# A change to a kernel

A Trainium2 kernel in raw Bass for eight cores. Each change is traced through the code before it is run; then its result is given, and at the end why.

## The inputs

From the reference program:

~~~python
kernel_name = 'mk_seq_postln_d1_jaxref_1024_1702a1'
def setup_inputs(seed: int = 0):
    np.random.seed(seed)
    _w = jnp.asarray
    def _L0_attn_setup():
        import jax, jax.numpy as jnp
        import numpy as np
        NUM_HEADS = 16
        key = jax.random.key(seed)
        ks = jax.random.split(key, 5)
        B, L, D = (2, 2048, 1024)
        x = jax.random.normal(ks[0], (B, L, D), dtype=jnp.float32)
        s = 1.0 / np.sqrt(D)
        Wqkv_w = jax.random.normal(ks[1], (3 * D, D), dtype=jnp.float32) * s
        Wqkv_b = jax.random.normal(ks[2], (3 * D,), dtype=jnp.float32) * 0.01
        out_w = jax.random.normal(ks[3], (D, D), dtype=jnp.float32) * s
        out_b = jax.random.normal(ks[4], (D,), dtype=jnp.float32) * 0.01
        return {'x': x, 'Wqkv_w': Wqkv_w, 'Wqkv_b': Wqkv_b, 'out_w': out_w, 'out_b': out_b}
    _L0_attn_in = _L0_attn_setup()
    def _L0_ffn_setup():
        import jax, jax.numpy as jnp
        import numpy as np
        DIM = 1024
        HIDDEN = 3072
        SCALE = 1.0 / 127.0
        def _dequant(w_int, dtype):
            return w_int.astype(dtype) * jnp.asarray(SCALE, dtype)
        key = jax.random.key(seed)
        k_x, k_g, k_u, k_d = jax.random.split(key, 4)
        x = jax.random.normal(k_x, (4, 2048, DIM), dtype=jnp.float32)
        w_gate = jax.random.randint(k_g, (HIDDEN, DIM), -127, 128, dtype=jnp.int32)
        w_up = jax.random.randint(k_u, (HIDDEN, DIM), -127, 128, dtype=jnp.int32)
        w_down = jax.random.randint(k_d, (DIM, HIDDEN), -127, 128, dtype=jnp.int32)
        return {'x': x, 'w_gate': w_gate, 'w_up': w_up, 'w_down': w_down}
    _L0_ffn_in = _L0_ffn_setup()
    _d = {
        "L0_attn_x": _L0_attn_in["x"],
        "L0_attn_Wqkv_w": _L0_attn_in["Wqkv_w"],
        "L0_attn_Wqkv_b": _L0_attn_in["Wqkv_b"],
        "L0_attn_out_w": _L0_attn_in["out_w"],
        "L0_attn_out_b": _L0_attn_in["out_b"],
        "L0_ffn_w_gate": _L0_ffn_in["w_gate"],
        "L0_ffn_w_up": _L0_ffn_in["w_up"],
        "L0_ffn_w_down": _L0_ffn_in["w_down"],
    }
    _x0 = _d["L0_attn_x"]
    _d["L0_attn_x"] = jax.random.normal(jax.random.fold_in(jax.random.key(seed), 1), (16, 2048, 1024), dtype=_x0.dtype)
    del _x0
    return _d
~~~

## The kernel

This version passes the check below.

~~~python
import contextlib
import numpy as np
import concourse.bass as bass
import concourse.mybir as mybir
from concourse.bass_utils import run_bass_kernel_spmd
F32 = mybir.dt.float32
BF16 = mybir.dt.bfloat16
I32 = mybir.dt.int32
AF = mybir.ActivationFunctionType
ALU = mybir.AluOpType
P = 128
D = 1024
DC = D // P
H3 = 3072
H3C = H3 // P
HEADS = 16
L = 2048
SEQS = 2
CHUNKS = SEQS * L // P
TILES = CHUNKS // 4
SCALE_K = 0.125
SQ = 1.0 / 127.0
EPS = 1e-5
SC, YO, ST = 2, 5, 7
SEMAPHORES = (
    "const", "cols", "vb", "ob", "wo0", "wo1", "xf0", "xf1", "xr0", "xr1", "tm0", "tm1", "fm0", "fm1",
    "xs0", "xs1", "xs2", "xs3", "wqa0", "wqa1", "wqa2", "wqa3", "wqb0", "wqb1", "wqb2", "wqb3", "wv0", "wv1",
    "cv2", "cv3", "cv4", "cv5", "cvd",
    "pair0", "pair1", "pair2", "pair3", "pair4", "pair5",
    "wd0", "wd1", "wd2", "wd3", "wd4", "wd5", "wd6",
    "lf0", "lf1", "lt0", "lt1", "lt2", "lt3", "out0", "out1", "out2",
    "proj", "aev", "dev", "kscale", "sc", "mask", "y", "yev", "S", "Sev", "kz", "kl", "ktev",
    "op", "xob", "res", "sq", "mean", "var", "sqrt", "rstd", "ln", "x1y",
    "g", "u", "silu", "h", "dn", "last",
)
def at_slot(h):
    return 8 * (h // 8) + 4 * (h % 2) + (h % 8) // 2
def s_evacs(G):
    return 2 * (G - G // 16)
GROUPS = 24 * TILES
def slot_of(N):
    return (N - 18) // 6 - 1, (N - 18) % 6
def bank_of(N):
    if N < 8:
        return N
    if N < 18:
        return (N + 1) % 2
    G, k = slot_of(N)
    par = G % 2
    return 1 - par if k in (2, 4) else par
def score_bank(G):
    return 1 - bank_of(18 + 6 * G)
def by_act(N):
    return N % 24 < 16 and N % 2 == 0
def evacuated(N):
    if N >= GROUPS:
        return ("h" if N % 2 else "silu"), (N - GROUPS) // 2 + 1
    T, idx = N // 24, N % 24
    if by_act(N):
        return "aev", 8 * T + idx // 2 + 1
    return "dev", 16 * T + (idx // 2 + 1 if idx < 16 else idx - 7)
def bank_free(N):
    if N < 18:
        return evacuated({8: 1, 9: 0}.get(N, N - 2))
    G, k = slot_of(N)
    if k == 1:
        return evacuated(N - 1)
    if k == 2 and G + 1 < CHUNKS:
        return "mask", 2 * (G + 1) + 1
    return evacuated(N - 3 if k == 2 else N - 2)
def gu_bank(f, hc):
    if f == 0 and hc < 12:
        return bank_of(GROUPS + 2 * hc)
    return 4 * (f % 2) + 2 * (hc % 2)
def up_bank(f, hc):
    if f == 0 and hc < 12:
        return bank_of(GROUPS + 2 * hc + 1)
    return gu_bank(f, hc) + 1
def dn_bank(f, cc):
    side = f % 2 if cc >= 2 else 1 - f % 2
    return 4 * side + 2 * (cc % 2)
WD_LOADS = [(0, 4), (4, 8), (8, 12), (12, 16), (16, 19), (19, 21), (21, 24)]
WD_OF = [i for i, (a, b) in enumerate(WD_LOADS) for _ in range(a, b)]
def build_core_program():
    nc = bass.Bass("TRN2", target_bir_lowering=False, dynamic_dma_scratch_size=8192)
    x_h = nc.dram_tensor("x", [SEQS * L, D], F32, kind="ExternalInput").ap()
    xT_h = nc.dram_tensor("xT", [TILES, P, DC, 512], F32, kind="ExternalInput").ap()
    wqa_h = nc.dram_tensor("wqa", [4, P, 2048], F32, kind="ExternalInput").ap()
    wqb_h = nc.dram_tensor("wqb", [4, P, DC * 256], F32, kind="ExternalInput").ap()
    wv_h = nc.dram_tensor("wv", [2, P, DC * 512], F32, kind="ExternalInput").ap()
    cols_h = nc.dram_tensor("cols", [P, 16], F32, kind="ExternalInput").ap()
    vb_h = nc.dram_tensor("vb", [1, D], F32, kind="ExternalInput").ap()
    wo_h = nc.dram_tensor("wo", [2, P, DC * 512], F32, kind="ExternalInput").ap()
    ob_h = nc.dram_tensor("ob", [1, D], F32, kind="ExternalInput").ap()
    wgu_h = nc.dram_tensor("wgu", [6, P, 8192], I32, kind="ExternalInput").ap()
    wd_h = nc.dram_tensor("wd", [P, H3C * D], I32, kind="ExternalInput").ap()
    out_h = nc.dram_tensor("out", [SEQS * L, D], F32, kind="ExternalOutput").ap()
    wgu_scr = nc.dram_tensor("wgu_scr", [4, P, 8192], BF16, kind="Internal").ap()
    wd_scr = nc.dram_tensor("wd_scr", [P, H3C * D], BF16, kind="Internal").ap()
    x1t_scr = nc.dram_tensor("x1t_scr", [CHUNKS, P, D], BF16, kind="Internal").ap()
    x1y_scr = nc.dram_tensor("x1y_scr", [CHUNKS * 4, 32, 4, 256], BF16, kind="Internal").ap()
    probe = nc.alloc_sbuf_tensor("_base_probe", [P, 4], F32)
    top = [nc.lookup_mloc(probe).addr]
    def put(name, shape, dtype, offset):
        return nc.alloc_sbuf_tensor_at(name, shape, dtype, offset=offset)
    def at(name, shape, dtype):
        o = (top[0] + 63) // 64 * 64
        n = 1
        for s in shape[1:]:
            n *= s
        top[0] = o + n * mybir.dt.size(dtype)
        return put(name, shape, dtype, o), o
    wqa, base = at("wqa_bf", [P, DC, 8, P], BF16)
    wqb, _ = at("wqb_bf", [P, 4, DC, 256], BF16)
    wv, _ = at("wv_bf", [P, 2, DC, 512], BF16)
    pairs = [None, None]
    pairs += [put("wgu%d" % j, [P, 2, DC, 512], BF16, base + 16384 * (j - 2)) for j in (2, 3, 4)]
    pairs[0], _ = at("wgu0", [P, 2, DC, 512], BF16)
    pairs[1], _ = at("wgu1", [P, 2, DC, 512], BF16)
    wo, base = at("wo_bf", [P, 2, DC, 512], BF16)
    pairs.append(put("wgu5", [P, 2, DC, 512], BF16, base))
    qk0, h_base = at("qk0", [P, 16, 512], BF16)
    v0, _ = at("v0", [P, 4, D], BF16)
    h_fm = put("h_fm", [P, H3C, 512], BF16, h_base)
    v1, wd_base = at("v1", [P, 4, D], BF16)
    qk1, _ = at("qk1", [P, 16, 512], BF16)
    at_sb, _ = at("at_sb", [P, HEADS, P], BF16)
    k_tm, _ = at("k_tm", [P, D], BF16)
    kz, _ = at("kz", [P, D], BF16)
    kl, _ = at("kl", [P, 2, 4, 256], BF16)
    y_fm, _ = at("y_fm", [P, DC, P], BF16)
    x1y, _ = at("x1y", [P, 2, D], BF16)
    S_sb, _ = at("S_sb", [P, DC, P], BF16)
    vb_bc, _ = at("vb_bc", [P, D], BF16)
    ob_bc, _ = at("ob_bc", [P, D], BF16)
    top[0] = wd_base + H3C * D * 2
    wd = put("wd_bf", [P, H3C, D], BF16, wd_base)
    qk, v = (qk0, qk1), (v0, v1)
    x_fm, base = at("x_fm", [P, 2, DC, 512], BF16)
    x1_fm = put("x1_fm", [P, 2, 16, DC, 32], BF16, base)
    h1f, _ = at("h1f", [P, 3, D], F32)
    xr, base = at("xr", [P, 2, D], F32)
    x1_in = put("x1_in", [P, 4, D], BF16, base)
    x1_tm, _ = at("x1_tm", [P, 2, D], BF16)
    silu_s, _ = at("silu_s", [P, 2, 512], BF16)
    sqs, _ = at("sqs", [P, D], BF16)
    mask, _ = at("mask", [P, P], BF16)
    cols, _ = at("cols_sb", [P, 16], F32)
    ones, _ = at("ones", [1, P], BF16)
    zeros, _ = at("zeros", [1, 512], BF16)
    eps, _ = at("eps", [P, 1], F32)
    stats, _ = at("stats", [P, 3, 8], F32)
    assert top[0] <= 229376, top[0]
    ps = nc.alloc_psum_tensor("ps", [P, 8, 512], F32)
    mask4 = mask[:].unsqueeze(1).to_broadcast([P, 4, P])
    mask12 = mask[:].unsqueeze(1).to_broadcast([P, 12, P])
    def two(b):
        return ps[:, b:b + 2, :].rearrange("p a n -> p (a n)")
    with contextlib.ExitStack() as ctx:
        sem = {n: ctx.enter_context(nc.semaphore(n)) for n in SEMAPHORES}
        block = ctx.enter_context(nc.Block())
        @block.tensor
        def _(e):
            def projection(T, idx):
                N = 24 * T + idx
                b = bank_of(N)
                if idx == 0:
                    e.wait_ge(sem["xf%d" % (T % 2)], 16 * ((T + 1) // 2))
                name, count = bank_free(N)
                e.wait_ge(sem[name], count)
                if idx < 16:
                    j = (idx - 8) // 2
                    if T == 0 and idx % 2 == 0:
                        e.wait_ge(sem["wqb%d" % j], 16)
                    for kc in range(DC):
                        w = wqa[:, kc, idx, :] if idx < 8 else wqb[:, j, kc, (idx % 2) * P:(idx % 2 + 1) * P]
                        ins = e.matmul(ps[:, b, :], w,
                                       x_fm[:, T % 2, kc, :], start=(kc == 0), stop=(kc == DC - 1))
                else:
                    n2, s = (idx - 16) // 4, idx % 4
                    if T == 0 and s == 0:
                        e.wait_ge(sem["wv%d" % n2], 16)
                    for kc in range(DC):
                        ins = e.matmul(ps[:, b, :], x_fm[:, T % 2, kc, s * P:(s + 1) * P],
                                       wv[:, n2, kc, :], start=(kc == 0), stop=(kc == DC - 1))
                ins.then_inc(sem["proj"], 1)
            def first_projections():
                for st in range(4):
                    e.wait_ge(sem["xs%d" % st], 16)
                    e.wait_ge(sem["wqa%d" % st], 16)
                    for j in range(8):
                        for kc in (2 * st, 2 * st + 1):
                            ins = e.matmul(ps[:, j, :], wqa[:, kc, j, :], x_fm[:, 0, kc, :],
                                           start=(kc == 0), stop=(kc == DC - 1))
                        if st == 3:
                            ins.then_inc(sem["proj"], 1)
            def gate(f, hc):
                n = 24 * f + hc
                b = gu_bank(f, hc)
                if hc == 0:
                    e.wait_ge(sem["lf%d" % (f % 2)], 64 * (f // 2 + 1))
                if f == 0 and hc % 4 == 0:
                    e.wait_ge(sem["pair%d" % (hc // 4)], 16)
                if f == 0 and hc < 12:
                    name, count = bank_free(GROUPS + 2 * hc)
                    e.wait_ge(sem[name], count)
                elif f == 0 and hc == 12:
                    e.wait_ge(sem["silu"], hc)
                elif f == 0 and hc == 13:
                    e.wait_ge(sem["mask"], 2 * CHUNKS)
                elif hc < 2:
                    e.wait_ge(sem["res"], CHUNKS + 4 * (f - 1) + hc + 1)
                else:
                    e.wait_ge(sem["silu"], n - 1)
                for kc in range(DC):
                    ins = e.matmul(ps[:, b, :], pairs[hc // 4][:, 0, kc, (hc % 4) * P:(hc % 4 + 1) * P],
                                   x1_fm[:, f % 2, :, kc, :], start=(kc == 0), stop=(kc == DC - 1))
                ins.then_inc(sem["g"], 1)
            def up(f, hc):
                n = 24 * f + hc
                b = up_bank(f, hc)
                if f == 0 and hc < 12:
                    name, count = bank_free(GROUPS + 2 * hc + 1)
                    e.wait_ge(sem[name], count)
                elif f == 0 and hc == 12:
                    e.wait_ge(sem["h"], hc)
                elif hc >= 2 and not (f == 0 and hc == 13):
                    e.wait_ge(sem["h"], n - 1)
                for kc in range(DC):
                    ins = e.matmul(ps[:, b, :], pairs[hc // 4][:, 1, kc, (hc % 4) * P:(hc % 4 + 1) * P],
                                   x1_fm[:, f % 2, :, kc, :], start=(kc == 0), stop=(kc == DC - 1))
                ins.then_inc(sem["u"], 1)
            def fill(G, k):
                T, idx = G // 4, 6 * (G % 4) + k
                if T < TILES - 1:
                    projection(T + 1, idx)
                elif idx % 2 == 0:
                    gate(0, idx // 2)
                else:
                    up(0, idx // 2)
            def scores(G):
                T, c = G // 4, G % 4
                if c == 0:
                    for N in (24 * T + 14, 24 * T + 15):
                        name, count = evacuated(N)
                        e.wait_ge(sem[name], count)
                name, count = evacuated(17 + 6 * G)
                e.wait_ge(sem[name], count)
                if G > 0:
                    e.wait_ge(sem["mask"], 2 * G)
                for h in range(HEADS):
                    r0, q = 64 * (h % 2), (h % 8) // 2
                    b = SC + 2 * (h // 8) + h % 2 - 1 if h > 7 or h % 2 else score_bank(G)
                    ins = e.matmul(ps[:, b, q * P:(q + 1) * P],
                                   qk[T % 2][r0:r0 + 64, 8 + h // 2, c * P:(c + 1) * P],
                                   qk[T % 2][r0:r0 + 64, h // 2, c * P:(c + 1) * P],
                                   start=(q == 0), stop=(q == 3), skip_group_check=True)
                    if h % 8 == 7:
                        ins.then_inc(sem["sc"], 1)
            def attend(G):
                T, c, g = G // 4, G % 4, G % 16
                if G > 0:
                    e.wait_ge(sem["res"], G)
                if g > 0:
                    e.wait_ge(sem["Sev"], s_evacs(G))
                    for pair in range(DC):
                        e.matmul(ps[:, YO + pair // 4, (pair % 4) * P:(pair % 4 + 1) * P],
                                 S_sb[:, pair, :], qk[T % 2][:, pair, c * P:(c + 1) * P],
                                 start=(pair % 4 == 0), stop=False, skip_group_check=True)
                e.wait_ge(sem["mask"], 2 * G + 2)
                name, count = evacuated(24 * T + 20 + c)
                e.wait_ge(sem[name], count)
                for h in range(HEADS):
                    r0, pair = 64 * (h % 2), h // 2
                    ins = e.matmul(ps[r0:r0 + 64, YO + pair // 4, (pair % 4) * P:(pair % 4 + 1) * P],
                                   v[T % 2][:, c, h * 64:(h + 1) * 64], at_sb[:, at_slot(h), :],
                                   start=(g == 0 and pair % 4 == 0), stop=True, skip_group_check=True)
                ins.then_inc(sem["y"], 1)
            def update_state(G):
                T, c, g = G // 4, G % 4, G % 16
                if g == 15:
                    return
                e.wait_ge(sem["ktev"], G + 1)
                if g == 0:
                    if G > 0:
                        e.wait_ge(sem["Sev"], s_evacs(G - 1))
                    e.matmul(ps[:, ST, :], ones[0:1, :], zeros[0:1, :], start=True, stop=True,
                             skip_group_check=True)
                for h in range(HEADS):
                    r0, pair = 64 * (h % 2), h // 2
                    ins = e.matmul(ps[r0:r0 + 64, ST, pair * 64:(pair + 1) * 64],
                                   k_tm[:, h * 64:(h + 1) * 64], v[T % 2][:, c, h * 64:(h + 1) * 64],
                                   start=False, stop=(g == 14), skip_group_check=True)
                ins.then_inc(sem["S"], 1)
            def out_projection(G):
                e.wait_ge(sem["yev"], G + 1)
                for n2 in range(2):
                    if G == 0:
                        e.wait_ge(sem["wo%d" % n2], 16)
                    for kc in range(DC):
                        ins = e.matmul(ps[:, YO + n2, :], y_fm[:, kc, :], wo[:, n2, kc, :],
                                       start=(kc == 0), stop=(kc == DC - 1))
                ins.then_inc(sem["op"], 1)
            def down(f, cc):
                b = dn_bank(f, cc)
                n = CHUNKS + 4 * f + cc
                if cc >= 2:
                    e.wait_ge(sem["h"], 24 * f + 21 + cc)
                elif f > 0:
                    e.wait_ge(sem["res"], n - 1)
                elif cc == 0:
                    e.wait_ge(sem["res"], CHUNKS)
                else:
                    e.wait_ge(sem["Sev"], s_evacs(CHUNKS - 1))
                if n == 2 * CHUNKS - 1:
                    for n2 in range(2):
                        for hc in range(H3C):
                            ins = e.matmul(ps[:, b + n2, :], h_fm[:, hc, cc * P:(cc + 1) * P],
                                           wd[:, hc, n2 * 512:(n2 + 1) * 512],
                                           start=(hc == 0), stop=(hc == H3C - 1))
                        ins.then_inc(sem["dn"], 1)
                    return
                for hc in range(H3C):
                    if cc == 0:
                        e.wait_ge(sem["h"], 24 * f + hc + 1)
                        if f == 0:
                            e.wait_ge(sem["wd%d" % WD_OF[hc]], 16)
                    for n2 in range(2):
                        ins = e.matmul(ps[:, b + n2, :], h_fm[:, hc, cc * P:(cc + 1) * P],
                                       wd[:, hc, n2 * 512:(n2 + 1) * 512],
                                       start=(hc == 0), stop=(hc == H3C - 1))
                ins.then_inc(sem["dn"], 1)
            e.wait_ge(sem["const"], 6)
            first_projections()
            for idx in range(8, 24):
                projection(0, idx)
                if idx == 18:
                    scores(0)
            for G in range(CHUNKS):
                fill(G, 0)
                attend(G)
                update_state(G)
                if G + 1 < CHUNKS:
                    scores(G + 1)
                fill(G, 1)
                fill(G, 2)
                fill(G, 3)
                out_projection(G)
                fill(G, 4)
                fill(G, 5)
            for hc in range(12, H3C):
                gate(0, hc)
                up(0, hc)
            for f in range(TILES):
                for hc in range(H3C if f else 0):
                    gate(f, hc)
                    up(f, hc)
                for cc in range(4):
                    down(f, cc)
        @block.vector
        def _(e):
            def evacuation(N):
                T, idx = N // 24, N % 24
                e.wait_ge(sem["proj"], N + 1)
                if idx < 16:
                    i = (idx + 8) % 16
                    e.tensor_scalar(qk[T % 2][:, i, :], ps[:, bank_of(N), :], SCALE_K if idx < 8 else 1.0,
                                    cols[:, i:i + 1], ALU.mult, ALU.add).then_inc(sem["dev"], 1)
                else:
                    n2, s = (idx - 16) // 4, idx % 4
                    e.tensor_tensor(v[T % 2][:, s, n2 * 512:(n2 + 1) * 512], ps[:, bank_of(N), :],
                                    vb_bc[:, n2 * 512:(n2 + 1) * 512], ALU.add).then_inc(sem["dev"], 1)
            def hidden(f, hc):
                n = 24 * f + hc
                e.wait_ge(sem["silu"], n + 1)
                e.wait_ge(sem["u"], n + 1)
                e.tensor_tensor(h_fm[:, hc, :], silu_s[:, n % 2, :], ps[:, up_bank(f, hc), :],
                                ALU.mult).then_inc(sem["h"], 1)
            def fill(G, k):
                T, idx = G // 4, 6 * (G % 4) + k
                if T < TILES - 1:
                    if not by_act(idx):
                        evacuation(24 * (T + 1) + idx)
                elif idx % 2:
                    hidden(0, idx // 2)
            def causal(G, part):
                e.wait_ge(sem["sc"], 2 * G + part + 1)
                if part == 0:
                    e.tensor_tensor(at_sb[:, 0:4, :], ps[:, score_bank(G), :].rearrange("p (b q) -> p b q", q=P),
                                    mask4, ALU.mult).then_inc(sem["mask"], 1)
                else:
                    e.tensor_tensor(at_sb[:, 4:16, :],
                                    ps[:, SC:SC + 3, :].rearrange("p a (b q) -> p (a b) q", q=P),
                                    mask12, ALU.mult).then_inc(sem["mask"], 1)
            def turn_k(t):
                T, c = t // 4, t % 4
                for N in (24 * T + 6, 24 * T + 7):
                    name, count = evacuated(N)
                    e.wait_ge(sem[name], count)
                if t > 0:
                    e.wait_ge(sem["kl"], 256 * t)
                e.transpose(kz[:].rearrange("p (j f b) -> p j f b", j=4, b=32),
                            qk[T % 2][:, 8:16, c * P:(c + 1) * P].rearrange("p f (j a) -> p j f a", a=32),
                            ).then_inc(sem["kz"], 1)
            def residual(G):
                e.wait_ge(sem["op"], G + 1)
                e.wait_ge(sem["xob"], G + 1)
                if G > 2:
                    e.wait_ge(sem["ln"], G - 2)
                e.scalar_tensor_tensor(h1f[:, G % 3, :], two(YO), 1.0, xr[:, G % 2, :], ALU.mult, ALU.add,
                                       accum_out=stats[:, G % 3, 0:1]).then_inc(sem["res"], 1)
            def residual2(f, cc):
                n = CHUNKS + 4 * f + cc
                q = 4 * f + cc
                e.wait_ge(sem["dn"], q + 1)
                e.wait_ge(sem["lt%d" % cc], 16 * (f + 1))
                if q > 2:
                    e.wait_ge(sem["out%d" % (n % 3)], 16 * (q // 3))
                else:
                    e.wait_ge(sem["ln"], n - 2)
                e.scalar_tensor_tensor(h1f[:, n % 3, :], two(dn_bank(f, cc)), SQ * SQ, x1_in[:, cc, :],
                                       ALU.mult, ALU.add,
                                       accum_out=stats[:, n % 3, 0:1]).then_inc(sem["res"], 1)
            def last_residual(half):
                n = 2 * CHUNKS - 1
                st = stats[:, n % 3, :]
                e.wait_ge(sem["dn"], 4 * TILES + half)
                if half == 0:
                    e.wait_ge(sem["lt3"], 16 * TILES)
                    e.wait_ge(sem["out%d" % (n % 3)], 16 * ((n - CHUNKS) // 3))
                c = slice(half * 512, (half + 1) * 512)
                e.scalar_tensor_tensor(h1f[:, n % 3, c], ps[:, dn_bank(TILES - 1, 3) + half, :], SQ * SQ, x1_in[:, 3, c],
                                       ALU.mult, ALU.add, accum_out=st[:, 2 * half:2 * half + 1]).then_inc(sem["res"], 1)
            def last_moments():
                n = 2 * CHUNKS - 1
                st = stats[:, n % 3, :]
                m = 2 * n
                e.wait_ge(sem["res"], n + 1)
                e.wait_ge(sem["sq"], n + 1)
                e.tensor_scalar(st[:, 4:5], st[:, 0:1], 1.0 / D, None, ALU.mult).then_inc(sem["mean"], 1)
                e.tensor_scalar(st[:, 6:7], st[:, 1:2], EPS, None, ALU.add).then_inc(sem["mean"], 1)
                last_residual(1)
                e.wait_ge(sem["res"], n + 2)
                e.wait_ge(sem["mean"], m + 2)
                e.scalar_tensor_tensor(st[:, 4:5], st[:, 2:3], 1.0 / D, st[:, 4:5],
                                       ALU.mult, ALU.add).then_inc(sem["mean"], 1)
                e.wait_ge(sem["mean"], m + 3)
                e.tensor_scalar_mul(st[:, 3:4], st[:, 4:5], -1.0).then_inc(sem["mean"], 1)
                e.wait_ge(sem["mean"], m + 4)
                e.scalar_tensor_tensor(st[:, 6:7], st[:, 4:5], st[:, 3:4], st[:, 6:7],
                                       ALU.mult, ALU.add).then_inc(sem["var"], 1)
                e.wait_ge(sem["sqrt"], n + 1)
                e.reciprocal(st[:, 7:8], st[:, 5:6]).then_inc(sem["rstd"], 1)
                e.wait_ge(sem["rstd"], n + 1)
                e.tensor_scalar(h1f[:, n % 3, 512:], h1f[:, n % 3, 512:], st[:, 3:4], st[:, 7:8],
                                ALU.add, ALU.mult).then_inc(sem["last"], 1)
            def moments(n):
                st = stats[:, n % 3, :]
                e.wait_ge(sem["res"], n + 1)
                e.tensor_scalar_mul(st[:, 2:3], st[:, 0:1], -1.0 / (D * D)).then_inc(sem["mean"], 1)
                e.tensor_scalar_mul(st[:, 3:4], st[:, 0:1], -1.0 / D).then_inc(sem["mean"], 1)
                e.wait_ge(sem["mean"], 2 * n + 2)
                e.wait_ge(sem["sq"], n + 1)
                e.scalar_tensor_tensor(st[:, 4:5], st[:, 0:1], st[:, 2:3], st[:, 1:2],
                                       ALU.mult, ALU.add).then_inc(sem["var"], 1)
            def reciprocal(n):
                e.wait_ge(sem["sqrt"], n + 1)
                e.reciprocal(stats[:, n % 3, 6:7], stats[:, n % 3, 5:6]).then_inc(sem["rstd"], 1)
            def turn_x1(G):
                e.wait_ge(sem["ln"], G + 1)
                if G > 1:
                    e.wait_ge(sem["fm%d" % (G % 2)], 16 * (G // 2))
                e.transpose(x1y[:, G % 2, :], x1_tm[:, G % 2, :]).then_inc(sem["x1y"], 1)
            e.wait_ge(sem["cols"], 16)
            e.tensor_scalar_mul(cols[:, 8:16], cols[:, 8:16], SCALE_K).then_inc(sem["kscale"], 1)
            e.wait_ge(sem["const"], 6)
            e.wait_ge(sem["kscale"], 1)
            for idx in (1, 3, 5, 7):
                evacuation(idx)
            turn_k(0)
            for idx in (9, 11, 13, 15):
                evacuation(idx)
            e.wait_ge(sem["vb"], 16)
            evacuation(16)
            evacuation(17)
            evacuation(18)
            causal(0, 0)
            evacuation(19)
            causal(0, 1)
            evacuation(20)
            turn_k(1)
            evacuation(21)
            evacuation(22)
            evacuation(23)
            for G in range(CHUNKS):
                fill(G, 0)
                if G + 1 < CHUNKS:
                    causal(G + 1, 0)
                fill(G, 1)
                if G + 1 < CHUNKS:
                    causal(G + 1, 1)
                fill(G, 2)
                fill(G, 3)
                if G + 2 < CHUNKS:
                    turn_k(G + 2)
                if G > 0:
                    turn_x1(G - 1)
                residual(G)
                fill(G, 4)
                moments(G)
                fill(G, 5)
                reciprocal(G)
            for f in range(TILES):
                for hc in range(0 if f else 12, H3C):
                    hidden(f, hc)
                    if f == 0 and hc == 13:
                        turn_x1(CHUNKS - 1)
                    if f > 0 and hc == 1:
                        reciprocal(CHUNKS + 4 * f - 1)
                for cc in range(4 if f < TILES - 1 else 3):
                    residual2(f, cc)
                    moments(CHUNKS + 4 * f + cc)
                    if cc < 3:
                        reciprocal(CHUNKS + 4 * f + cc)
            last_residual(0)
            last_moments()
        @block.scalar
        def _(e):
            def evacuation(N):
                T, idx = N // 24, N % 24
                i = (idx + 8) % 16
                e.wait_ge(sem["proj"], N + 1)
                e.activation(qk[T % 2][:, i, :], ps[:, bank_of(N), :], AF.Identity, bias=cols[:, i:i + 1],
                             scale=SCALE_K if idx < 8 else 1.0).then_inc(sem["aev"], 1)
            def silu(f, hc):
                n = 24 * f + hc
                e.wait_ge(sem["g"], n + 1)
                if n > 1:
                    e.wait_ge(sem["h"], n - 1)
                e.activation(silu_s[:, n % 2, :], ps[:, gu_bank(f, hc), :], AF.Silu,
                             scale=SQ).then_inc(sem["silu"], 1)
            def fill(G, k):
                T, idx = G // 4, 6 * (G % 4) + k
                if T < TILES - 1:
                    if by_act(idx):
                        evacuation(24 * (T + 1) + idx)
                elif idx % 2 == 0:
                    silu(0, idx // 2)
            def square(n):
                e.wait_ge(sem["res"], n + 1)
                e.activation(sqs[:], h1f[:, n % 3, :], AF.Square, scale=1.0 / 32.0,
                             accum_out=stats[:, n % 3, 1:2]).then_inc(sem["sq"], 1)
            def root(n):
                e.wait_ge(sem["var"], n + 1)
                e.activation(stats[:, n % 3, 5:6], stats[:, n % 3, 4:5], AF.Sqrt,
                             bias=eps[:]).then_inc(sem["sqrt"], 1)
            def k_tokens(G):
                e.wait_ge(sem["kl"], 256 * (G + 1))
                if G > 0:
                    e.wait_ge(sem["S"], s_evacs(G) // 2)
                e.activation(k_tm[:].rearrange("p (f i b) -> p f i b", f=DC, b=32),
                             kl[:, G % 2, :, :].rearrange("p i (f b) -> p f i b", b=32),
                             AF.Copy).then_inc(sem["ktev"], 1)
            e.wait_ge(sem["kscale"], 1)
            e.wait_ge(sem["const"], 6)
            for idx in range(0, 16, 2):
                evacuation(idx)
            k_tokens(0)
            for G in range(CHUNKS):
                fill(G, 0)
                e.wait_ge(sem["y"], G + 1)
                e.activation(y_fm[:].rearrange("p a n -> p (a n)"), two(YO), AF.Copy).then_inc(sem["yev"], 1)
                if (G + 1) % 16 > 0:
                    e.wait_ge(sem["S"], s_evacs(G + 1) // 2)
                    for r0 in (0, 64):
                        e.activation(S_sb[r0:r0 + 64, :, r0:r0 + 64],
                                     ps[r0:r0 + 64, ST, :].rearrange("p (a d) -> p a d", d=64),
                                     AF.Copy).then_inc(sem["Sev"], 1)
                fill(G, 2)
                if G + 1 < CHUNKS:
                    k_tokens(G + 1)
                fill(G, 4)
                square(G)
                root(G)
            for f in range(TILES):
                for hc in range(0 if f else 12, H3C):
                    silu(f, hc)
                    if f > 0 and hc == 1:
                        root(CHUNKS + 4 * f - 1)
                for cc in range(4 if f < TILES - 1 else 3):
                    square(CHUNKS + 4 * f + cc)
                    if cc < 3:
                        root(CHUNKS + 4 * f + cc)
            n = 2 * CHUNKS - 1
            st = stats[:, n % 3, :]
            for half in range(2):
                e.wait_ge(sem["res"], n + 1 + half)
                e.activation(sqs[:, half * 512:(half + 1) * 512], h1f[:, n % 3, half * 512:(half + 1) * 512],
                             AF.Square, scale=1.0 / 32.0,
                             accum_out=st[:, 1 + 4 * half:2 + 4 * half]).then_inc(sem["sq"], 1)
            e.wait_ge(sem["sq"], n + 2)
            e.wait_ge(sem["var"], n + 1)
            e.activation(st[:, 5:6], st[:, 5:6], AF.Sqrt, bias=st[:, 6:7]).then_inc(sem["sqrt"], 1)
            e.wait_ge(sem["last"], 1)
            e.dma_start(out=out_h[(CHUNKS - 1) * P:, 512:], in_=h1f[:, n % 3, 512:]).then_inc(sem["last"], 16)
            e.wait_ge(sem["last"], 17)
        @block.gpsimd
        def _(e):
            def load_x_fm(T):
                if T > 1:
                    e.wait_ge(sem["proj"], 24 * (T - 1))
                e.dma_start(out=x_fm[:, T % 2, :, :], in_=xT_h[T],
                            max_dma_last_dim=8192).then_inc(sem["xf%d" % (T % 2)], 16)
            def convert(k):
                if k < 16:
                    c = slice((k % 4) * 2048, (k % 4 + 1) * 2048)
                    e.dma_start(out=wgu_scr[k // 4][:, c], in_=wgu_h[2 + k // 4][:, c],
                                max_dma_last_dim=8192).then_inc(sem["cv%d" % (2 + k // 4)], 16)
                elif k < 28:
                    c = slice((k - 16) * 2048, (k - 15) * 2048)
                    e.dma_start(out=wd_scr[:, c], in_=wd_h[:, c],
                                max_dma_last_dim=8192).then_inc(sem["cvd"], 16)
            def add_bias(G):
                e.wait_ge(sem["xr%d" % (G % 2)], 16 * (G // 2 + 1))
                e.tensor_tensor(xr[:, G % 2, :], xr[:, G % 2, :], ob_bc[:], ALU.add).then_inc(sem["xob"], 1)
            def normalise(n, dest):
                st = stats[:, n % 3, :]
                e.wait_ge(sem["rstd"], n + 1)
                e.tensor_scalar(dest, h1f[:, n % 3, :], st[:, 3:4], st[:, 6:7],
                                ALU.add, ALU.mult).then_inc(sem["ln"], 1)
            for st in range(4):
                e.dma_start(out=x_fm[:, 0, 2 * st:2 * st + 2, :], in_=xT_h[0][:, 2 * st:2 * st + 2, :],
                            max_dma_last_dim=8192).then_inc(sem["xs%d" % st], 16)
                e.dma_start(out=wqa[:, 2 * st:2 * st + 2, :, :], in_=wqa_h[st],
                            max_dma_last_dim=8192).then_inc(sem["wqa%d" % st], 16)
            e.memset(mask[:], 1.0).then_inc(sem["const"], 1)
            e.wait_ge(sem["const"], 1)
            e.affine_select(out=mask[:], in_=mask[:], compare_op=ALU.is_ge, fill=0.0, base=0,
                            pattern=[[1, P]], channel_multiplier=-1).then_inc(sem["const"], 1)
            e.memset(ones[:], 1.0).then_inc(sem["const"], 1)
            e.memset(zeros[:], 0.0).then_inc(sem["const"], 1)
            e.memset(eps[:], EPS).then_inc(sem["const"], 1)
            e.memset(S_sb[:], 0.0).then_inc(sem["const"], 1)
            for j in range(4):
                e.dma_start(out=wqb[:, j, :, :], in_=wqb_h[j],
                            max_dma_last_dim=8192).then_inc(sem["wqb%d" % j], 16)
            e.dma_start(out=vb_bc[:], in_=vb_h.partition_broadcast(P)).then_inc(sem["vb"], 16)
            for n2 in range(2):
                e.dma_start(out=wv[:, n2, :, :], in_=wv_h[n2],
                            max_dma_last_dim=8192).then_inc(sem["wv%d" % n2], 16)
            load_x_fm(1)
            e.dma_start(out=ob_bc[:], in_=ob_h.partition_broadcast(P)).then_inc(sem["ob"], 16)
            for n2 in range(2):
                e.dma_start(out=wo[:, n2, :, :], in_=wo_h[n2],
                            max_dma_last_dim=8192).then_inc(sem["wo%d" % n2], 16)
            e.wait_ge(sem["ob"], 16)
            add_bias(0)
            for G in range(CHUNKS):
                T = G // 4
                if G + 1 < CHUNKS:
                    add_bias(G + 1)
                if G % 4 == 0 and T + 2 < TILES:
                    load_x_fm(T + 2)
                if G in (1, 2):
                    e.dma_start(out=pairs[G - 1][:].rearrange("p a b c -> p (a b c)"), in_=wgu_h[G - 1],
                                max_dma_last_dim=8192).then_inc(sem["pair%d" % (G - 1)], 16)
                if G >= 3:
                    convert(2 * (G - 3))
                    convert(2 * (G - 3) + 1)
                if G > 1:
                    e.wait_ge(sem["tm%d" % (G % 2)], 16 * (G // 2))
                    e.wait_ge(sem["x1y"], G - 1)
                normalise(G, x1_tm[:, G % 2, :])
            for n in range(CHUNKS, 2 * CHUNKS - 1):
                normalise(n, h1f[:, n % 3, :])
            n = 2 * CHUNKS - 1
            st = stats[:, n % 3, :]
            e.wait_ge(sem["rstd"], n + 1)
            e.tensor_scalar(h1f[:, n % 3, :512], h1f[:, n % 3, :512], st[:, 3:4], st[:, 7:8],
                            ALU.add, ALU.mult).then_inc(sem["ln"], 1)
        @block.sync
        def _(e):
            def load_xr(G):
                if G > 1:
                    e.wait_ge(sem["res"], G - 1)
                e.dma_start(out=xr[:, G % 2, :], in_=x_h[G * P:(G + 1) * P, :]).then_inc(sem["xr%d" % (G % 2)], 16)
            def move_k(t):
                e.wait_ge(sem["kz"], t + 1)
                if t > 1:
                    e.wait_ge(sem["ktev"], t - 1)
                for i in range(4):
                    for j in range(4):
                        e.dma_start(out=kl[32 * j:32 * j + 32, t % 2, i, :],
                                    in_=kz[32 * i:32 * i + 32, 256 * j:256 * j + 256]).then_inc(sem["kl"], 16)
            def store_x1(G):
                e.wait_ge(sem["ln"], G + 1)
                e.dma_start(out=x1t_scr[G], in_=x1_tm[:, G % 2, :]).then_inc(sem["tm%d" % (G % 2)], 16)
            def store_x1y(G):
                e.wait_ge(sem["x1y"], G + 1)
                e.dma_start(out=x1y_scr[4 * G:4 * G + 4].rearrange("i b j n -> (i b) (j n)"),
                            in_=x1y[:, G % 2, :]).then_inc(sem["fm%d" % (G % 2)], 16)
            def load_x1f(f):
                e.wait_ge(sem["fm0"], 16 * (2 * f + 2))
                e.wait_ge(sem["fm1"], 16 * (2 * f + 2))
                if f < 2:
                    e.wait_ge(sem["proj"], 24 * (TILES - 1 + f))
                else:
                    e.wait_ge(sem["u"], 24 * (f - 1))
                for j in range(4):
                    e.dma_start(out=x1_fm[32 * j:32 * j + 32, f % 2, :, :, :].rearrange("p c k a -> p c (k a)"),
                                in_=x1y_scr[16 * f:16 * f + 16, :, j, :].rearrange("c b n -> b c n"),
                                ).then_inc(sem["lf%d" % (f % 2)], 16)
            def load_x1(f, cc):
                n = CHUNKS + 4 * f + cc
                e.wait_ge(sem["tm%d" % (cc % 2)], 16 * (2 * f + cc // 2 + 1))
                if f > 0:
                    e.wait_ge(sem["res"], n - 3)
                e.dma_start(out=x1_in[:, cc, :], in_=x1t_scr[4 * f + cc]).then_inc(sem["lt%d" % cc], 16)
            def load_pair(j):
                e.wait_ge(sem["cv%d" % j], 64)
                e.dma_start(out=pairs[j][:].rearrange("p a b c -> p (a b c)"),
                            in_=wgu_scr[j - 2]).then_inc(sem["pair%d" % j], 16)
            def load_wd(i):
                a, b = WD_LOADS[i]
                e.dma_start(out=wd[:, a:b, :].rearrange("p a n -> p (a n)"),
                            in_=wd_scr[:, a * D:b * D]).then_inc(sem["wd%d" % i], 16)
            def store_out(q):
                n = CHUNKS + q
                e.wait_ge(sem["ln"], n + 1)
                c = slice(0, 512) if q == CHUNKS - 1 else slice(0, D)
                e.dma_start(out=out_h[q * P:(q + 1) * P, c], in_=h1f[:, n % 3, c]).then_inc(sem["out%d" % (n % 3)], 16)
            e.dma_start(out=cols[:], in_=cols_h).then_inc(sem["cols"], 16)
            move_k(0)
            e.wait_ge(sem["wv1"], 16)
            load_xr(0)
            move_k(1)
            load_xr(1)
            for G in range(CHUNKS):
                if G == CHUNKS - 6:
                    load_x1f(0)
                if G == CHUNKS - 4:
                    e.wait_ge(sem["proj"], 24 * TILES)
                    load_pair(2)
                    load_pair(3)
                    load_pair(4)
                    load_x1f(1)
                if G + 2 < CHUNKS:
                    move_k(G + 2)
                if G > 0:
                    store_x1y(G - 1)
                if G + 2 < CHUNKS:
                    load_xr(G + 2)
                store_x1(G)
            e.wait_ge(sem["ktev"], CHUNKS)
            e.wait_ge(sem["op"], CHUNKS)
            e.wait_ge(sem["xob"], CHUNKS)
            load_pair(5)
            e.wait_ge(sem["cvd"], 16 * 12)
            for i in (6, 0, 1, 2, 3, 4):
                load_wd(i)
            e.wait_ge(sem["res"], CHUNKS)
            for cc in range(4):
                load_x1(0, cc)
            store_x1y(CHUNKS - 1)
            e.wait_ge(sem["fm0"], 16 * CHUNKS // 2)
            e.wait_ge(sem["fm1"], 16 * CHUNKS // 2)
            load_wd(5)
            for f in range(TILES):
                if f > 0 and f + 1 < TILES:
                    load_x1f(f + 1)
                for cc in range(4):
                    if f + 1 < TILES:
                        load_x1(f + 1, cc)
                    store_out(4 * f + cc)
            e.wait_ge(sem["out0"], 16 * 11)
            e.wait_ge(sem["out1"], 16 * 10)
            e.wait_ge(sem["out2"], 16 * 11)
    return nc
_NC_CACHE = {}
def kernel(L0_attn_x, L0_attn_Wqkv_w, L0_attn_Wqkv_b, L0_attn_out_w,
           L0_attn_out_b, L0_ffn_w_gate, L0_ffn_w_up, L0_ffn_w_down):
    x = np.ascontiguousarray(np.asarray(L0_attn_x, dtype=np.float32))
    wqkv = np.asarray(L0_attn_Wqkv_w, np.float32)
    bias = np.asarray(L0_attn_Wqkv_b, np.float32)
    wqa = np.ascontiguousarray(wqkv[D:2 * D].reshape(8, P, 4, 2, P).transpose(2, 4, 3, 0, 1)).reshape(4, P, 2048)
    wqb = np.ascontiguousarray(wqkv[:D].reshape(4, 256, DC, P).transpose(0, 3, 2, 1)).reshape(4, P, DC * 256)
    wv = np.ascontiguousarray(wqkv[2 * D:].reshape(2, 512, DC, P).transpose(0, 3, 2, 1)).reshape(2, P, DC * 512)
    cols = np.ascontiguousarray(bias[:2 * D].reshape(16, P).T)
    vb = np.ascontiguousarray(bias[2 * D:].reshape(1, D))
    wo = np.ascontiguousarray(np.asarray(L0_attn_out_w, np.float32).reshape(2, 512, DC, P)
                              .transpose(0, 3, 2, 1)).reshape(2, P, DC * 512)
    ob = np.ascontiguousarray(np.asarray(L0_attn_out_b, np.float32).reshape(1, D))
    gu = np.stack([np.asarray(L0_ffn_w_gate, np.int32), np.asarray(L0_ffn_w_up, np.int32)])
    wgu = np.ascontiguousarray(gu.reshape(2, 6, 512, 4, DC, 32).transpose(1, 3, 5, 0, 4, 2)).reshape(6, P, 8192)
    wd = np.ascontiguousarray(np.asarray(L0_ffn_w_down, np.int32).reshape(D, H3C, P)
                              .transpose(2, 1, 0)).reshape(P, H3C * D)
    if "nc" not in _NC_CACHE:
        _NC_CACHE["nc"] = build_core_program()
    nc = _NC_CACHE["nc"]
    in_maps = []
    for core in range(8):
        xc = x[2 * core:2 * core + 2].reshape(SEQS * L, D)
        xT = np.ascontiguousarray(xc.reshape(TILES, 512, DC, P).transpose(0, 3, 2, 1))
        in_maps.append({
            "x": np.ascontiguousarray(xc), "xT": xT, "wqa": wqa, "wqb": wqb, "wv": wv, "cols": cols, "vb": vb,
            "wo": wo, "ob": ob, "wgu": wgu, "wd": wd,
        })
    res = run_bass_kernel_spmd(nc, in_maps, core_ids=list(range(8)))
    return np.concatenate([r["out"].reshape(SEQS, L, D) for r in res.results], axis=0)
~~~

## The check

Each version is built for the chip and then run in the instruction-level simulator with its race detector on. The run must end, and the outputs must be finite and agree with the reference within bounds. A version can fail by a data race, a semaphore race, a deadlock, NaN or inf, wrong values, a read of memory that it has not written, or a refusal by the build. The simulator fills memory that was never written with NaN and refuses most reads of bytes that still belong to an earlier tile. The race detector takes semaphore waits and drains, with what follows from them, as order. Queue order serves between TensorE's matmuls and transposes, except in the row-tile case below; on another engine it does not order a compute instruction's write after an earlier compute instruction's read, whatever the distance. It also counts as data races, when nothing orders them, two engines on one PSUM bank and 32-partition quadrant, reads included; two matmuls from different row tiles of one tiling mode into one bank and quadrant; and two Pool instructions in which different Q7 cores both read or both write the same 16 partitions, the cores being counted from each operand's start partition. A wait on an engine's compute instruction covers its earlier compute instructions. Most reads of SBUF or PSUM bytes last written under another tensor's name are refused, padding included.

## Change 1, to the kernel above

~~~diff
--- before.py
+++ after.py
@@ -29,7 +29,7 @@
     "pair0", "pair1", "pair2", "pair3", "pair4", "pair5",
     "wd0", "wd1", "wd2", "wd3", "wd4", "wd5", "wd6",
     "lf0", "lf1", "lt0", "lt1", "lt2", "lt3", "out0", "out1", "out2",
-    "proj", "aev", "dev", "kscale", "sc", "mask", "y", "yev", "S", "Sev", "kz", "kl", "ktev",
+    "proj", "aev", "dev", "kscale", "sc", "mask", "y", "yev", "S", "Sev", "kT", "ktev",
     "op", "xob", "res", "sq", "mean", "var", "sqrt", "rstd", "ln", "x1y",
     "g", "u", "silu", "h", "dn", "last",
 )
@@ -126,8 +126,7 @@
     qk1, _ = at("qk1", [P, 16, 512], BF16)
     at_sb, _ = at("at_sb", [P, HEADS, P], BF16)
     k_tm, _ = at("k_tm", [P, D], BF16)
-    kz, _ = at("kz", [P, D], BF16)
-    kl, _ = at("kl", [P, 2, 4, 256], BF16)
+    ident, _ = at("ident", [P, P], BF16)
     y_fm, _ = at("y_fm", [P, DC, P], BF16)
     x1y, _ = at("x1y", [P, 2, D], BF16)
     S_sb, _ = at("S_sb", [P, DC, P], BF16)
@@ -152,6 +151,7 @@
     stats, _ = at("stats", [P, 3, 8], F32)
     assert top[0] <= 229376, top[0]
     ps = nc.alloc_psum_tensor("ps", [P, 8, 512], F32)
+    tr = ps[:, YO, :].bitcast(BF16)
     mask4 = mask[:].unsqueeze(1).to_broadcast([P, 4, P])
     mask12 = mask[:].unsqueeze(1).to_broadcast([P, 12, P])
     def two(b):
@@ -294,6 +294,7 @@
                 ins.then_inc(sem["S"], 1)
             def out_projection(G):
                 e.wait_ge(sem["yev"], G + 1)
+                e.wait_ge(sem["ktev"], min(G + 2, CHUNKS))
                 for n2 in range(2):
                     if G == 0:
                         e.wait_ge(sem["wo%d" % n2], 16)
@@ -301,6 +302,16 @@
                         ins = e.matmul(ps[:, YO + n2, :], y_fm[:, kc, :], wo[:, n2, kc, :],
                                        start=(kc == 0), stop=(kc == DC - 1))
                 ins.then_inc(sem["op"], 1)
+            def k_transposes(G):
+                T, c = G // 4, G % 4
+                for N in (24 * T + 6, 24 * T + 7):
+                    name, count = evacuated(N)
+                    e.wait_ge(sem[name], count)
+                if G > 0:
+                    e.wait_ge(sem["yev"], G)
+                for fc in range(DC):
+                    ins = e.transpose(tr[:, fc * P:(fc + 1) * P], qk[T % 2][:, 8 + fc, c * P:(c + 1) * P], ident[:])
+                ins.then_inc(sem["kT"], 1)
             def down(f, cc):
                 b = dn_bank(f, cc)
                 n = CHUNKS + 4 * f + cc
@@ -330,12 +341,14 @@
                                        wd[:, hc, n2 * 512:(n2 + 1) * 512],
                                        start=(hc == 0), stop=(hc == H3C - 1))
                 ins.then_inc(sem["dn"], 1)
-            e.wait_ge(sem["const"], 6)
+            e.wait_ge(sem["const"], 8)
             first_projections()
             for idx in range(8, 24):
                 projection(0, idx)
                 if idx == 18:
                     scores(0)
+                if idx == 20:
+                    k_transposes(0)
             for G in range(CHUNKS):
                 fill(G, 0)
                 attend(G)
@@ -344,6 +357,8 @@
                     scores(G + 1)
                 fill(G, 1)
                 fill(G, 2)
+                if G + 1 < CHUNKS:
+                    k_transposes(G + 1)
                 fill(G, 3)
                 out_projection(G)
                 fill(G, 4)
@@ -392,16 +407,6 @@
                     e.tensor_tensor(at_sb[:, 4:16, :],
                                     ps[:, SC:SC + 3, :].rearrange("p a (b q) -> p (a b) q", q=P),
                                     mask12, ALU.mult).then_inc(sem["mask"], 1)
-            def turn_k(t):
-                T, c = t // 4, t % 4
-                for N in (24 * T + 6, 24 * T + 7):
-                    name, count = evacuated(N)
-                    e.wait_ge(sem[name], count)
-                if t > 0:
-                    e.wait_ge(sem["kl"], 256 * t)
-                e.transpose(kz[:].rearrange("p (j f b) -> p j f b", j=4, b=32),
-                            qk[T % 2][:, 8:16, c * P:(c + 1) * P].rearrange("p f (j a) -> p j f a", a=32),
-                            ).then_inc(sem["kz"], 1)
             def residual(G):
                 e.wait_ge(sem["op"], G + 1)
                 e.wait_ge(sem["xob"], G + 1)
@@ -473,11 +478,10 @@
                 e.transpose(x1y[:, G % 2, :], x1_tm[:, G % 2, :]).then_inc(sem["x1y"], 1)
             e.wait_ge(sem["cols"], 16)
             e.tensor_scalar_mul(cols[:, 8:16], cols[:, 8:16], SCALE_K).then_inc(sem["kscale"], 1)
-            e.wait_ge(sem["const"], 6)
+            e.wait_ge(sem["const"], 8)
             e.wait_ge(sem["kscale"], 1)
             for idx in (1, 3, 5, 7):
                 evacuation(idx)
-            turn_k(0)
             for idx in (9, 11, 13, 15):
                 evacuation(idx)
             e.wait_ge(sem["vb"], 16)
@@ -488,7 +492,6 @@
             evacuation(19)
             causal(0, 1)
             evacuation(20)
-            turn_k(1)
             evacuation(21)
             evacuation(22)
             evacuation(23)
@@ -501,8 +504,6 @@
                     causal(G + 1, 1)
                 fill(G, 2)
                 fill(G, 3)
-                if G + 2 < CHUNKS:
-                    turn_k(G + 2)
                 if G > 0:
                     turn_x1(G - 1)
                 residual(G)
@@ -555,14 +556,12 @@
                 e.activation(stats[:, n % 3, 5:6], stats[:, n % 3, 4:5], AF.Sqrt,
                              bias=eps[:]).then_inc(sem["sqrt"], 1)
             def k_tokens(G):
-                e.wait_ge(sem["kl"], 256 * (G + 1))
+                e.wait_ge(sem["kT"], G + 1)
                 if G > 0:
                     e.wait_ge(sem["S"], s_evacs(G) // 2)
-                e.activation(k_tm[:].rearrange("p (f i b) -> p f i b", f=DC, b=32),
-                             kl[:, G % 2, :, :].rearrange("p i (f b) -> p f i b", b=32),
-                             AF.Copy).then_inc(sem["ktev"], 1)
+                e.activation(k_tm[:], tr, AF.Copy).then_inc(sem["ktev"], 1)
             e.wait_ge(sem["kscale"], 1)
-            e.wait_ge(sem["const"], 6)
+            e.wait_ge(sem["const"], 8)
             for idx in range(0, 16, 2):
                 evacuation(idx)
             k_tokens(0)
@@ -633,8 +632,12 @@
                             max_dma_last_dim=8192).then_inc(sem["xs%d" % st], 16)
                 e.dma_start(out=wqa[:, 2 * st:2 * st + 2, :, :], in_=wqa_h[st],
                             max_dma_last_dim=8192).then_inc(sem["wqa%d" % st], 16)
+            e.memset(ident[:], 0.0).then_inc(sem["const"], 1)
+            e.wait_ge(sem["const"], 1)
+            e.affine_select(out=ident[:], in_=ident[:], compare_op=ALU.not_equal, fill=1.0, base=0,
+                            pattern=[[-1, P]], channel_multiplier=1).then_inc(sem["const"], 1)
             e.memset(mask[:], 1.0).then_inc(sem["const"], 1)
-            e.wait_ge(sem["const"], 1)
+            e.wait_ge(sem["const"], 3)
             e.affine_select(out=mask[:], in_=mask[:], compare_op=ALU.is_ge, fill=0.0, base=0,
                             pattern=[[1, P]], channel_multiplier=-1).then_inc(sem["const"], 1)
             e.memset(ones[:], 1.0).then_inc(sem["const"], 1)
@@ -684,14 +687,6 @@
                 if G > 1:
                     e.wait_ge(sem["res"], G - 1)
                 e.dma_start(out=xr[:, G % 2, :], in_=x_h[G * P:(G + 1) * P, :]).then_inc(sem["xr%d" % (G % 2)], 16)
-            def move_k(t):
-                e.wait_ge(sem["kz"], t + 1)
-                if t > 1:
-                    e.wait_ge(sem["ktev"], t - 1)
-                for i in range(4):
-                    for j in range(4):
-                        e.dma_start(out=kl[32 * j:32 * j + 32, t % 2, i, :],
-                                    in_=kz[32 * i:32 * i + 32, 256 * j:256 * j + 256]).then_inc(sem["kl"], 16)
             def store_x1(G):
                 e.wait_ge(sem["ln"], G + 1)
                 e.dma_start(out=x1t_scr[G], in_=x1_tm[:, G % 2, :]).then_inc(sem["tm%d" % (G % 2)], 16)
@@ -730,10 +725,8 @@
                 c = slice(0, 512) if q == CHUNKS - 1 else slice(0, D)
                 e.dma_start(out=out_h[q * P:(q + 1) * P, c], in_=h1f[:, n % 3, c]).then_inc(sem["out%d" % (n % 3)], 16)
             e.dma_start(out=cols[:], in_=cols_h).then_inc(sem["cols"], 16)
-            move_k(0)
             e.wait_ge(sem["wv1"], 16)
             load_xr(0)
-            move_k(1)
             load_xr(1)
             for G in range(CHUNKS):
                 if G == CHUNKS - 6:
@@ -744,8 +737,6 @@
                     load_pair(3)
                     load_pair(4)
                     load_x1f(1)
-                if G + 2 < CHUNKS:
-                    move_k(G + 2)
                 if G > 0:
                     store_x1y(G - 1)
                 if G + 2 < CHUNKS:
~~~

### Trace

1. The diff, hunk by hunk.
 - Semaphores: `kz` and `kl` go, `kT` comes.
 - SBUF: `kz` (2048 bytes) and `kl` (4096) go, `ident` (256) takes their place, inside the span that `wd_bf` later covers.
 - PSUM: `tr` is a BF16 view of bank YO=5.
 - `out_projection` gains a wait on `ktev`.
 - `k_transposes(G)` is new on TensorE, after projection 20 for chunk 0 and after `fill(G, 2)` for G+1.
 - `const` waits go from 6 to 8.
 - `turn_k` leaves VectorE, `move_k` leaves the sync queue.
 - `k_tokens` reads `tr` after `kT`.
 - GpSimd builds `ident` first, and the mask's wait becomes 3.

2. `const`. The increments in GpSimd order are ident memset 1, ident select 2, mask memset 3, mask select 4, ones 5, zeros 6, eps 7, S_sb 8. The ident select waits for 1, the mask select for 3, and TensorE, VectorE and ScalarE for 8. `ident` is therefore fully written, under its own name, before the first transpose.

3. Legality of the transposes. Input `qk` is BF16 and the output is BF16 in PSUM; the Trainium skill's PSUM page has transposes writing the input dtype uncast. Eight blocks of 128 elements give 1024 × 2 = 2048 bytes, exactly one bank. Every run is unit-step, even and 4-byte aligned, so each element lands at its own address. The layout is right too: `tr[token, fc*128 + feature]` matches `k_tm[:, h*64:...]`.

4. Does the transpose read finished keys? `evacuated(24*T + 6)` is `aev` 8T+4, and `evacuated(24*T + 7)` is `dev` 16T+4. Together they cover idx 0 to 7, which is rows i = 8 to 15. For chunk 4 (T=1) these are projections 30 and 31, made in iteration 1. The overwrite of that `qk` slot by tile T+2 follows a `proj` count of a later TensorE instruction, which covers the earlier transposes. Closed.

5. Bank 5 before a transpose. For chunk 0, bank 5 last held projection 5, evacuated as `dev` 3, and `dev` 4 is awaited. `scores(0)` uses banks 2, 3, 4 and `score_bank(0)`, which is 0 or 1. For G+1, `e.wait_ge(sem["yev"], G)` with the argument G+1 means chunk G's y has been copied out. `attend(G)` itself had waited for `res` G, so the previous residual read is over. Closed.

6. Bank 5 after a transpose, middle trip G=10. `k_transposes(11)` raises `kT` to 12, ScalarE's `k_tokens(11)` reads `tr` and raises `ktev` to 12, and `out_projection(10)` waits for min(12, 32) = 12 before it writes banks 5 and 6. `attend(11)` comes later still. On the last trip, G=31, there is no transpose and the wait is 32, already reached by `k_tokens(31)`. Closed for these trips.

7. Bank 5 after the first transpose. `k_transposes(0)` stands after projection 20; no `out_projection` precedes `attend(0)`. What keeps `attend(0)` from writing bank 5 while `k_tokens(0)` reads it? The TensorE instructions between are projections 21 to 23, then `fill(0, 0)` = projection 24, then `attend(0)`.
 - Projections 21, 22 and 23 wait through `bank_free` on `dev` counts, since idx 16 and up belong to VectorE. Projection 24 has G=0, k=0 and waits on `evacuated(22)`, again `dev`. Its `xf1` wait comes from a DMA.
 - `attend(0)` skips `if G > 0` and `if g > 0`, and waits for `mask` 2 and `evacuated(20)`, a `dev` count.
 - VectorE never waits on `ktev`, nor on any ScalarE instruction after `k_tokens(0)` by that point. The ScalarE evacuation of 24 follows `k_tokens(0)`, but nothing up to `attend(0)` waits for it.

 The first wait on `ktev` 1 is in `update_state(0)`, behind `attend(0)`'s matmuls into `ps[r0:r0 + 64, YO + ...]`. So a ScalarE read and TensorE writes of bank 5, all quadrants, have no order between them. In real time the copy may well finish first, but nothing orders it.

8. Progress. ScalarE does evacuations 0 to 14, then `k_tokens(0)` on `kT` 1, which needs only `aev` 4 and `dev` 4. In iteration G, `k_tokens(G+1)` waits for `kT` G+2 and the `S` count that the `update_state` calls through G reach; TensorE reaches both without a ScalarE step behind `k_tokens(G+1)`: fill 1 needs the read of fill 0's bank, and fill 2 needs `mask` 2G+3 from VectorE. No cycle shows.

9. The moved SBUF names against `wd`. Offsets from `wd_base`: v1 0, qk1 8192, at_sb 24576, k_tm 28672, ident 30720, y_fm 30976, x1y 33024 to 37120, S_sb to 39168, vb_bc to 41216, ob_bc to 43264. Earlier, x1y stood at 38912 to 43008, exactly rows 19 to 21, the bytes of `load_wd(5)`, which is issued last, after the `fm0` and `fm1` waits. Now x1y lies in rows 16 to 19, bytes 32768 to 38912: that is `load_wd(4)`.

10. What orders `load_wd(4)`? The sync queue waits for `ktev`, `op` and `xob` at 32 and `cvd` at 192, then issues 6, 0, 1, 2, 3, 4. Only later does it issue `store_x1y(CHUNKS - 1)`. `store_x1y(30)` reads x1y slot 0, bytes 33024 to 35072, and its `fm0` count is not awaited before `load_wd(4)`. VectorE's `turn_x1(31)` writes slot 1, 35072 to 37120, after `ln` 32, with no wait on `wd4`. The DMA page of the Trainium skill gives no order to two DMAs of one queue. So the load, the transpose write and both stores conflict unordered; wd rows 16 to 18 or x1y would be overwritten.

11. The other moved names. S_sb, y_fm, ident and at_sb are last read by TensorE before `op` 32, and ob_bc before `xob` 32. vb_bc's last reader is an evacuation whose `dev` count TensorE awaited before then. These close.

12. Weighing. Two unordered pairs stand: bank 5 between `k_tokens(0)` and `attend(0)`, met near the start, and x1y under `load_wd(4)`, near the end of attention. Both follow from missing waits on every schedule, and the bank 5 pair comes first. Wrong values or a read of another name's bytes would be later consequences of the second. The forecast is a data race.

Verdict before the run: it fails with a data race (chance of passing: 3 in 100).

### Result

The version failed with a data race.

~~~text
PsumBankConflict: PSUM bank conflict (core 0): PE WRITE(ps) and the earlier Activation READ(ps) both use PSUM bank 5, partitions 0-31, and nothing orders them: the earlier instruction is Activation instruction #9 and engine PE is only synchronized with Activation instructions through #8.
Prior Instruction I-11831 : ACT Activation out=[dt.bfloat16@k_tm_59_set:[[1024, 128], [1, 1024]]] in=[dt.bfloat16@ps_set+5120:[[8192, 128], [1, 1024]], 0, 1, 0] func=ActivationFunctionType.Copy  update:S[ktev]++1
Current Instruction I-348 :  PE Matmult out=[dt.float32@ps_set+2560:[[4096, 64], [1, 128]]] in=[dt.bfloat16@at_sb_58_set:[[2048, 128], [1, 128]], dt.bfloat16@v0_54_set:[[4096, 128], [1, 64]]] start_tensor_calc=True stop_tensor_calc=True tile_size=(128, 64) tile_position=(0, 0) 
~~~

## Trying a fix

Step 7 found it: Activation instruction #9 is `k_tokens(0)`, and PE I-348 is the first `attend(0)` matmul into bank 5. PE knows Activation only through #8; a `ktev` wait is missing. Step 10's overlap of `x1y` with `load_wd(4)` needs repair too.

~~~diff
--- before.py
+++ after.py
@@ -127,10 +127,10 @@
     at_sb, _ = at("at_sb", [P, HEADS, P], BF16)
     k_tm, _ = at("k_tm", [P, D], BF16)
-    ident, _ = at("ident", [P, P], BF16)
     y_fm, _ = at("y_fm", [P, DC, P], BF16)
-    x1y, _ = at("x1y", [P, 2, D], BF16)
     S_sb, _ = at("S_sb", [P, DC, P], BF16)
     vb_bc, _ = at("vb_bc", [P, D], BF16)
     ob_bc, _ = at("ob_bc", [P, D], BF16)
+    x1y, _ = at("x1y", [P, 2, D], BF16)
+    ident, _ = at("ident", [P, P], BF16)
     top[0] = wd_base + H3C * D * 2
     wd = put("wd_bf", [P, H3C, D], BF16, wd_base)
@@ -262,4 +262,6 @@
                 if G > 0:
                     e.wait_ge(sem["res"], G)
+                else:
+                    e.wait_ge(sem["ktev"], 1)
                 if g > 0:
                     e.wait_ge(sem["Sev"], s_evacs(G))
~~~

The new wait orders `k_tokens(0)` before `attend(0)`; its `kT` is already issued, so no cycle arises. Later chunks have `res` behind `op` and `ktev`. The reordered names put `x1y` at 38912 to 43008, exactly `load_wd(5)`, and `ident` at 43008 in `load_wd(6)`, last read before `op` 32. `y_fm`, `S_sb` and both biases are finished before any load. The space total stays. The remaining risk is a fault in later transposes that the early stop hid. Chance of passing: 87 in 100.

The patched version passed the check.

The run confirms that the `ktev` wait closes the bank 5 pair, and it reported no fault in the later transposes; the patched version was not run on a chip. It cures the fault and keeps the whole change. `update_state(0)` needed `ktev` 1 anyway, so only an overlap of `attend(0)` with the copy is given up. The move of `x1y` follows from the offsets, but no run tested it alone, so it is not proven by a run.

## Why change 1 failed

The rule is that two engines on one PSUM bank and 32-partition quadrant, reads included, need an order. It comes from the check's message and from the Trainium skill's PSUM page, which makes an overlap a hardware error with wrong data. In the first kernel `k_tokens` read `kl` in SBUF, so these matmuls met no such read. Whether the copy, four projections ahead of the write, would ever overlap it on a chip is not run.

The trace in hindsight. Step 7 decided it. Step 8 is false in saying `kT` 1 "needs only `aev` 4 and `dev` 4": the transposes stand in the TensorE queue behind `scores(0)`, which needs `aev` 8 and `dev` 10, and behind projection 20, which needs `mask` 1. Its finding of no cycle stands, and the patched version ran to the end. Step 10 is too broad where it gives two DMAs of one queue no order: within one ring a later write does come after an earlier read. Nothing is ordered across the engines over which a DMA may be spread, though, and the conflict of `load_wd(4)` with the write of `turn_x1(31)` does not depend on it.

The x1y fault of steps 9 and 10 was never reached, so no run shows it. The patched version lacks it: x1y takes the bytes of rows 19 and 20 again, and `load_wd(5)` follows the `fm0` and `fm1` waits.

To carry over. When a PSUM bank gets a new reader on another engine, check the first loop trip separately: guards such as `if G > 0`, and a wait placed in a call that has not yet run, can leave that trip's write unordered.
